# Double-buffered scatter indices and per-parity scatter semaphores in the expert dispatch

A Trainium2 kernel in raw Bass, reviewed for correctness before it was run.

## The reference

~~~python
import numpy as np
import jax
import jax.numpy as jnp
def _softmax(x, axis=-1):
    return jax.nn.softmax(x, axis=axis)
def _gelu(x):
    return jax.nn.gelu(x, approximate=True)
def _silu(x):
    return jax.nn.silu(x)
def _sigmoid(x):
    return jax.nn.sigmoid(x)
def _layernorm(x, axis=-1, eps=1e-05):
    m = jnp.mean(x, axis=axis, keepdims=True)
    v = jnp.var(x, axis=axis, keepdims=True)
    return (x - m) / jnp.sqrt(v + eps)
def _scatter_add(tgt, idx, src, axis=0):
    return tgt.at[idx].add(src)
def _segment_sum(src, seg, n):
    return jax.ops.segment_sum(src, seg, n)
kernel_name = 'mk_xattn_ffn_d2_seqx_r8_f35d84'
def setup_inputs(seed: int=0):
    np.random.seed(seed)
    _w = jnp.asarray
    def _rec_inputs():
        import jax
        import jax.numpy as jnp
        _rk = jax.random.key(seed)
        x = -0.0005207 + 1.001 * jax.random.normal(jax.random.fold_in(_rk, 1), (32, 128, 128), jnp.float32)
        _lenS = 128 - jax.random.randint(jax.random.fold_in(_rk, 7), (32,), 0, max(1, 128 // 4) + 1, jnp.int32)
        _lenS2 = 77 - jax.random.randint(jax.random.fold_in(_rk, 8), (32,), 0, max(1, 77 // 4) + 1, jnp.int32)
        _ctx_1024P = jax.random.normal(jax.random.fold_in(_rk, 11), (32, 16, 128), jnp.float32)
        _ctx_1024c = jax.random.dirichlet(jax.random.fold_in(_rk, 511), 0.3 * jnp.ones((16,), jnp.float32), (32, 77))
        _ctx_1024t = jnp.einsum('bsk,bkd->bsd', _ctx_1024c, _ctx_1024P)
        _ctx_1024t = _ctx_1024t * jax.lax.rsqrt(jnp.mean(jnp.square(_ctx_1024t)) + 1e-12) * 0.953939
        ctx_1024 = 2.81802e-05 + 1.00001 * (_ctx_1024t + 0.3 * jax.random.normal(jax.random.fold_in(_rk, 611), (32, 77, 128), jnp.float32))
        return (x, ctx_1024)
    x, ctx_1024 = _rec_inputs()
    def _L0_xattn_setup():
        import jax, jax.numpy as jnp
        import numpy as np
        E = 128
        H = 16
        D = E // H
        key = jax.random.key(seed)
        ks = jax.random.split(key, 12)
        B, Tq, Tk = (2, 128, 1024)
        s = 0.02
        return {'hidden_states': jax.random.normal(ks[0], (B, Tq, E), jnp.float32), 'key_value_states': jax.random.normal(ks[1], (B, Tk, E), jnp.float32), 'Wq': jax.random.normal(ks[2], (E, E), jnp.float32) * s, 'bq': jnp.zeros((E,), jnp.float32), 'Wk': jax.random.normal(ks[3], (E, E), jnp.float32) * s, 'bk': jnp.zeros((E,), jnp.float32), 'Wv': jax.random.normal(ks[4], (E, E), jnp.float32) * s, 'bv': jnp.zeros((E,), jnp.float32), 'Wo': jax.random.normal(ks[5], (E, E), jnp.float32) * s, 'bo': jnp.zeros((E,), jnp.float32), 'stride': 16}
    _L0_xattn_all = _L0_xattn_setup()
    _L0_xattn_in = {k: v for k, v in _L0_xattn_all.items() if k in ('Wq', 'bq', 'Wk', 'bk', 'Wv', 'bv', 'Wo', 'bo')}
    del _L0_xattn_all
    def _L0_ffn_setup():
        import jax, jax.numpy as jnp
        import numpy as np
        key = jax.random.key(seed)
        k1, k2, k3, k4 = jax.random.split(key, 4)
        B, T, M = (4, 256, 128)
        E, F = (16, 512)
        x = jax.random.normal(k1, (B, T, M), dtype=jnp.float32) * 0.02
        Wg = jax.random.normal(k2, (M, E), dtype=jnp.float32) * 0.02
        w1 = jax.random.normal(k3, (E, M, F), dtype=jnp.float32) * 0.02
        w2 = jax.random.normal(k4, (E, F, M), dtype=jnp.float32) * 0.02
        return {'x': x, 'Wg': Wg, 'w1': w1, 'w2': w2}
    _L0_ffn_all = _L0_ffn_setup()
    _L0_ffn_in = {k: v for k, v in _L0_ffn_all.items() if k in ('Wg', 'w1', 'w2')}
    del _L0_ffn_all
    def _L1_xattn_setup():
        import jax, jax.numpy as jnp
        import numpy as np
        B, T, D = (8, 256, 128)
        key = jax.random.key(seed)
        kq, kk, kv = jax.random.split(key, 3)
        return {'query': jax.random.normal(kq, (B, T, D), dtype=jnp.float32), 'key': jax.random.normal(kk, (B, T, D), dtype=jnp.float32), 'value': jax.random.normal(kv, (B, T, D), dtype=jnp.float32)}
    _L1_xattn_all = _L1_xattn_setup()
    _L1_xattn_in = {k: v for k, v in _L1_xattn_all.items() if k in ()}
    del _L1_xattn_all
    def _L1_ffn_setup():
        import jax, jax.numpy as jnp
        import numpy as np
        B, T, H = (2, 256, 128)
        I = 512
        HEADS = 4
        RET = 128
        NUM_EXPERTS = 512
        NUM_KEYS = 64
        K = 8
        key = jax.random.key(seed)
        ks = jax.random.split(key, 7)
        return {'hidden_states': jax.random.normal(ks[0], (B, T, H), jnp.float32), 'W_up': jax.random.normal(ks[1], (I, H), jnp.float32) * 0.02, 'W_down': jax.random.normal(ks[2], (H, I), jnp.float32) * 0.02, 'W_q': jax.random.normal(ks[3], (HEADS * RET, H), jnp.float32) * 0.02, 'keys': jax.random.normal(ks[4], (HEADS, NUM_KEYS, 2, RET // 2), jnp.float32) * 0.02, 'down_embed': jax.random.normal(ks[5], (NUM_EXPERTS, H), jnp.float32) * 0.02, 'up_embed': jax.random.normal(ks[6], (NUM_EXPERTS, H), jnp.float32) * 0.02}
    _L1_ffn_all = _L1_ffn_setup()
    _L1_ffn_in = {k: v for k, v in _L1_ffn_all.items() if k in ('W_up', 'W_down', 'W_q', 'keys', 'down_embed', 'up_embed')}
    del _L1_ffn_all
    return {'x': x, 'ctx_1024': ctx_1024, 'L0_xattn_Wq': _L0_xattn_in['Wq'], 'L0_xattn_bq': _L0_xattn_in['bq'], 'L0_xattn_Wk': _L0_xattn_in['Wk'], 'L0_xattn_bk': _L0_xattn_in['bk'], 'L0_xattn_Wv': _L0_xattn_in['Wv'], 'L0_xattn_bv': _L0_xattn_in['bv'], 'L0_xattn_Wo': _L0_xattn_in['Wo'], 'L0_xattn_bo': _L0_xattn_in['bo'], 'L0_ffn_Wg': _L0_ffn_in['Wg'], 'L0_ffn_w1': _L0_ffn_in['w1'], 'L0_ffn_w2': _L0_ffn_in['w2'], 'L1_ffn_W_up': _L1_ffn_in['W_up'], 'L1_ffn_W_down': _L1_ffn_in['W_down'], 'L1_ffn_W_q': _L1_ffn_in['W_q'], 'L1_ffn_keys': _L1_ffn_in['keys'], 'L1_ffn_down_embed': _L1_ffn_in['down_embed'], 'L1_ffn_up_embed': _L1_ffn_in['up_embed']}
def reference(x, ctx_1024, L0_xattn_Wq, L0_xattn_bq, L0_xattn_Wk, L0_xattn_bk, L0_xattn_Wv, L0_xattn_bv, L0_xattn_Wo, L0_xattn_bo, L0_ffn_Wg, L0_ffn_w1, L0_ffn_w2, L1_ffn_W_up, L1_ffn_W_down, L1_ffn_W_q, L1_ffn_keys, L1_ffn_down_embed, L1_ffn_up_embed):
    import jax
    import jax.numpy as jnp
    def _L0_xattn_ref(hidden_states, key_value_states, Wq, bq, Wk, bk, Wv, bv, Wo, bo, stride):
        import jax, jax.numpy as jnp
        import numpy as np
        E = 128
        H = 16
        D = E // H
        B, Tq, _ = hidden_states.shape
        Tk = key_value_states.shape[1]
        scaling = D ** (-0.5)
        Q = (hidden_states @ Wq.T + bq).reshape(B, Tq, H, D).transpose(0, 2, 1, 3)
        K = (key_value_states @ Wk.T + bk).reshape(B, Tk, H, D).transpose(0, 2, 1, 3)
        V = (key_value_states @ Wv.T + bv).reshape(B, Tk, H, D).transpose(0, 2, 1, 3)
        m = Tk // stride
        idx = jnp.arange(H)[:, None] + stride * jnp.arange(m)[None, :]
        gather = idx[None, :, :, None]
        Kg = jnp.take_along_axis(K, gather, axis=2)
        Vg = jnp.take_along_axis(V, gather, axis=2)
        scores = jnp.einsum('bhqd,bhkd->bhqk', Q, Kg) * scaling
        attn = jax.nn.softmax(scores, axis=-1)
        out = jnp.einsum('bhqk,bhkd->bhqd', attn, Vg)
        out = out.transpose(0, 2, 1, 3).reshape(B, Tq, E)
        return out @ Wo.T + bo
    def _L0_ffn_ref(x, Wg, w1, w2):
        import jax, jax.numpy as jnp
        import numpy as np
        d = x.shape[-1]
        xr = x.reshape(-1, d)
        S = xr.shape[0]
        E = Wg.shape[1]
        C = (S + E - 1) // E
        gate = jax.nn.softmax(xr @ Wg, axis=-1)
        idx = jnp.argmax(gate, axis=1)
        gates_s = jnp.take_along_axis(gate, idx[:, None], axis=1)[:, 0]
        onehot = jax.nn.one_hot(idx, E, dtype=jnp.int32)
        loc = jnp.sum((jnp.cumsum(onehot, axis=0) - 1) * onehot, axis=1)
        valid = loc < C
        loc_pad = jnp.minimum(loc, C)
        dispatched = jnp.zeros((E, C + 1, d), dtype=x.dtype).at[idx, loc_pad].set(xr)
        dispatched = dispatched[:, :C]
        h = jax.nn.relu(jnp.einsum('ecm,emf->ecf', dispatched, w1))
        expert_out = jnp.einsum('ecf,efm->ecm', h, w2)
        gathered = expert_out[idx, jnp.minimum(loc, C - 1)]
        combined = gathered * (gates_s * valid.astype(x.dtype))[:, None]
        return combined.reshape(x.shape)
    def _L1_xattn_ref(query, key, value):
        import jax, jax.numpy as jnp
        import numpy as np
        B, T, D = (8, 256, 128)
        d = query.shape[-1]
        scores = jnp.einsum('bqd,bkd->bqk', query, key) * d ** (-0.5)
        tril = jnp.tril(jnp.ones((query.shape[1], key.shape[1]), dtype=bool))
        scores = jnp.where(tril, scores, -jnp.inf)
        attn = jax.nn.softmax(scores, axis=-1)
        return jnp.einsum('bqk,bkd->bqd', attn, value)
    def _L1_ffn_ref(hidden_states, W_up, W_down, W_q, keys, down_embed, up_embed):
        import jax, jax.numpy as jnp
        import numpy as np
        B, T, H = (2, 256, 128)
        I = 512
        HEADS = 4
        RET = 128
        NUM_EXPERTS = 512
        NUM_KEYS = 64
        K = 8
        b, t, hd = hidden_states.shape
        h, nk, _, n = keys.shape
        q = jnp.einsum('btd,ed->bte', hidden_states, W_q)
        q = q.reshape(b, t, 2, h, n).transpose(2, 0, 1, 3, 4)
        sim = jnp.einsum('pbthn,hkpn->pbthk', q, keys)
        scores_xy, idx_xy = jax.lax.top_k(sim, K)
        sx, sy = (scores_xy[0], scores_xy[1])
        ix, iy = (idx_xy[0], idx_xy[1])
        all_scores = (sx[..., :, None] + sy[..., None, :]).reshape(b, t, h, K * K)
        all_idx = (ix[..., :, None] * nk + iy[..., None, :]).reshape(b, t, h, K * K)
        scores, pk = jax.lax.top_k(all_scores, K)
        indices = jnp.take_along_axis(all_idx, pk, axis=-1)
        de = down_embed[indices]
        ue = up_embed[indices]
        w = jax.nn.silu(jnp.einsum('btd,bthkd->bthk', hidden_states, de) * jax.nn.softmax(scores, axis=-1))
        experts_states = jnp.einsum('bthk,bthkd->btd', w, ue)
        dense = jnp.einsum('bti,di->btd', jax.nn.silu(jnp.einsum('btd,id->bti', hidden_states, W_up)), W_down)
        return dense + experts_states
    x = x + _L0_xattn_ref(_layernorm(x, axis=-1), ctx_1024, L0_xattn_Wq, L0_xattn_bq, L0_xattn_Wk, L0_xattn_bk, L0_xattn_Wv, L0_xattn_bv, L0_xattn_Wo, L0_xattn_bo, 16)
    x = x + _L0_ffn_ref(_layernorm(x, axis=-1), L0_ffn_Wg, L0_ffn_w1, L0_ffn_w2)
    x = x + _L1_xattn_ref(_layernorm(x, axis=-1), ctx_1024, ctx_1024)
    x = x + _L1_ffn_ref(_layernorm(x, axis=-1), L1_ffn_W_up, L1_ffn_W_down, L1_ffn_W_q, L1_ffn_keys, L1_ffn_down_embed, L1_ffn_up_embed)
    return x
_drawn_inputs = setup_inputs
def setup_inputs(seed=0):
    import zlib
    import numpy as np
    out = dict(_drawn_inputs(seed))
    spreads = {'L0_xattn_bq': (0.0, 0.8),
     'L0_xattn_bk': (0.0, 0.8),
     'L0_xattn_bv': (0.0, 0.401),
     'L0_xattn_bo': (0.0, 0.1)}
    factors = {'L0_xattn_Wq': 8.0,
     'L0_xattn_Wk': 8.0,
     'L0_ffn_Wg': 8.0,
     'L0_ffn_w1': 8.0,
     'L0_ffn_w2': 8.0,
     'L1_ffn_W_q': 8.0,
     'L1_ffn_keys': 8.0,
     'L1_ffn_down_embed': 8.0,
     'L1_ffn_up_embed': 7.226}
    for name, (base, spread) in spreads.items():
        noise = np.random.default_rng([zlib.crc32(name.encode()), seed]).standard_normal(out[name].shape)
        drawn = base * np.exp(spread * noise) if base else spread * noise
        out[name] = jnp.asarray(drawn.astype(out[name].dtype))
    for name, factor in factors.items():
        out[name] = (out[name] * factor).astype(out[name].dtype)
    return out
~~~

## The kernel before

This version failed with a data race:

~~~text
RaceCondition: Single-core race (core 0)
WRITE(scatter_row_sb) without proper synchronization with prior op READ(scatter_row_sb) that updates scattered0 to 16, but this WRITE only waited on scattered0 >= 0.
Prior Instruction I-471 :  PL DMACopy out=[dt.float32@slots_set:[[128, 8192], [1, 128]]] in=[dt.float32@xh0_sb_set:[[512, 128], [1, 128]], dt.uint32@scatter_row_sb_set:[[8, 128], [1, 1]], R[Pool_last_index_469]] queue=qPoolDynamic mode=Copy oob_is_err=True cce_op=AluOpType.bypass single_packet=False ant_dge_precooked=False  update:S[scattered0]+=16
Current Instruction I-537 :  PL TensorCopy wait:S[pool_steps]>=49 out=[dt.uint32@scatter_row_sb_set:[[8, 128], [1, 8]]] in=[dt.float32@row_f_sb_set:[[8, 128], [1, 8]]]  update:S[rows_ready]++1
~~~

Parts that the change does not touch are left out, as marked.

~~~python
from contextlib import ExitStack
import numpy as np
import concourse.bass as bass
from concourse import mybir
F32 = mybir.dt.float32
BF16 = mybir.dt.bfloat16
U32 = mybir.dt.uint32
ALU = mybir.AluOpType
ACT = mybir.ActivationFunctionType
AXX = mybir.AxisListType.X
P = 128
D = 128
NT = 32
BT = 4
TT = 2 * BT
NB = NT // BT
NI = NB // 2
TK = 77
HEADS_A = 16
DH = D // HEADS_A
KJ = TK // HEADS_A
KA = KJ * HEADS_A
NE = 16
CAP = NT * P // NE
F = 512
FC = F // P
NBUF = 4
HP = 4
NK = 64
TOP = 8
PE_N = 512
XI = PE_N // NK
LATE = 4
SUMS = TOP + (TOP - 1) * LATE
DENSE = XI * NK
WIDE = DENSE + SUMS
HD = 1
EPS = 1e-5
MASKED = -1e30
DUMP = NT * P
class Steps:
    def __init__(self, eng, sem):
        self.eng, self.sem, self.n = eng, sem, 0
    def turn(self):
        self.eng.sem_clear(self.sem)
        self.n = 0
    def mark(self, ins):
        ins.then_inc(self.sem, 1)
        self.n += 1
        return self.n
    def need(self, n):
        self.eng.wait_ge(self.sem, n)
    def __call__(self, ins):
        self.need(self.mark(ins))
def program(nc, a):
    with ExitStack() as ctx:
        def sb(name, shape, dt=F32):
            return ctx.enter_context(nc.sbuf_tensor(f"{name}_sb", shape, dt))
        def sem(name):
            return ctx.enter_context(nc.semaphore(name))
        bank = [ctx.enter_context(nc.psum_tensor(f"bank{n}", [P, 512], F32)) for n in range(8)]
        two = range(2)
        x_all = sb("x_all", [P, NT, D])
        ctx_nat = sb("ctx_nat", [TK, NT, D])
        ctx_t = sb("ctx_t", [P, NT, TK])
        ident = sb("ident", [P, P])
        head_mask = sb("head_mask", [P, KA])
        before = sb("before", [P, P], BF16)
        ones_bf = sb("ones_bf", [P, P], BF16)
        causal = sb("causal", [P, TK])
        expert_less = sb("expert_less", [P, NE])
        centre = sb("centre", [P, P])
        dump_row = sb("dump_row", [P, NT])
        minus_half = sb("minus_half", [P, TT])
        arena = sb("arena", [P, 4, HP * WIDE])
        vv = [arena[:, p, :].rearrange("p (h w) -> p h w", h=HP) for p in two]
        pp = [arena[:, 2 + p, :].rearrange("p (h w) -> p h w", h=HP) for p in two]
        zeros = arena[:, 2, 0:1024]
        he = [arena[:, 0, p * FC * CAP:(p + 1) * FC * CAP].rearrange("p (c s) -> p c s", c=FC) for p in two]
        xe = [arena[:, 1, b * CAP:(b + 1) * CAP].rearrange("p (s d) -> p s d", s=2) for b in range(NBUF)]
        xe_t = [arena[:, 1, (NBUF + p) * CAP:(NBUF + p + 1) * CAP] for p in two]
        ye = [arena[:, 1, (NBUF + 2 + p) * CAP:(NBUF + 3 + p) * CAP].rearrange("p (s d) -> p s d", s=2) for p in two]
        xh_t = [arena[:, 3, p * BT * P:(p + 1) * BT * P].rearrange("p (b t) -> p b t", b=BT) for p in two]
        wq = sb("wq", [P, D])
        wk_t = sb("wk_t", [P, D])
        wv_t = sb("wv_t", [P, D])
        wo_t = sb("wo_t", [P, D])
        bq = sb("bq", [P, 1])
        bk = sb("bk", [P, 1])
        bv = sb("bv", [P, 1])
        bo_rows = sb("bo_rows", [KA, D])
        wg = sb("wg", [P, NE])
        wg_c = sb("wg_c", [P, NE])
        bq_rows = sb("bq_rows", [P, P])
        w_up_t = sb("w_up_t", [P, F])
        w_down_t = sb("w_down_t", [P, FC, D])
        down_t = sb("down_t", [P, PE_N])
        up_e = sb("up_e", [P, FC, D])
        wq1 = sb("wq1", [P, HP, D])
        keys1 = sb("keys1", [P, HP, NK])
        z1 = sb("z1", [P, 2 * HP * NK])
        gate = sb("gate", [P, NT])
        gather_row = sb("gather_row", [P, NT])
        bn = sb("bn", [P, TT, 6])
        bn2 = sb("bn2", [P, TT, 6])
        mv, mv2 = sb("mv", [P, TT, 2]), sb("mv2", [P, TT, 2])
        ve, rstd, nm, nb, ve2, rstd2, nm2, nb2 = (sb(n, [P, TT]) for n in "ve rstd nm nb ve2 rstd2 nm2 nb2".split())
        xn = [sb(f"xn{p}", [P, BT, D]) for p in two]
        xn_t = [sb(f"xn_t{p}", [P, BT, P]) for p in two]
        km = [sb(f"km{p}", [P, BT, KA]) for p in two]
        vm = [sb(f"vm{p}", [P, BT, KA]) for p in two]
        gk = [sb(f"gk{p}", [P, BT, KA]) for p in two]
        uv = [sb(f"uv{p}", [KA, BT, D]) for p in two]
        smax = [sb(f"smax{p}", [P, BT * HEADS_A]) for p in two]
        ssum = [sb(f"ssum{p}", [P, BT * HEADS_A]) for p in two]
        attn = [sb(f"attn{p}", [P, BT, KA]) for p in two]
        attn_t = [sb(f"attn_t{p}", [KA, BT, P]) for p in two]
        xh = [sb(f"xh{p}", [P, BT, D]) for p in two]
        logit = sb("logit", [P, TT, NE])
        lmax = sb("lmax", [P, TT])
        lexp = sb("lexp", [P, TT, NE])
        lsum = sb("lsum", [P, TT])
        e_less = sb("e_less", [P, TT])
        onehot = sb("onehot", [P, TT, NE], BF16)
        oh_sums = sb("oh_sums", [P, BT, NE], BF16)
        carry = sb("carry", [P, NE], BF16)
        place = sb("place", [P, TT, NE])
        loc = sb("loc", [P, TT])
        valid = sb("valid", [P, TT])
        row_f = sb("row_f", [P, TT])
        scatter_row = sb("scatter_row", [P, TT], U32)
        w1 = [sb(f"w1_{b}", [P, F]) for b in range(NBUF)]
        w2 = [sb(f"w2_{b}", [P, FC, D]) for b in range(NBUF)]
        made_row = [sb(f"made_row{p}", [P, BT], U32) for p in two]
        yg = [sb(f"yg{p}", [P, BT, D]) for p in two]
        rows_of = [xh, yg]
        sc = [sb(f"sc{p}", [P, BT, TK]) for p in two]
        cmax = [sb(f"cmax{p}", [P, BT]) for p in two]
        csum = [sb(f"csum{p}", [P, BT]) for p in two]
        p_t = [sb(f"p_t{p}", [TK, BT, P]) for p in two]
        x3_t = sb("x3_t", [P, NT, P])
        first = [sb(f"first{p}", [P, HP, 3 * TOP]) for p in two]
        sim_y = [sb(f"sim_y{p}", [P, HP - 1, NK]) for p in two]
        picked = [sb(f"picked{p}", [P, HP, WIDE]) for p in two]
        xt = [sb(f"xt{p}", [P, P]) for p in two]
        h1 = [sb(f"h1{p}", [P, FC, P]) for p in two]
        near = [sb(f"near{p}", [P, HP, 3 * TOP]) for p in two]
        pair = [sb(f"pair{p}", [P, HP, SUMS]) for p in two]
        best = [sb(f"best{p}", [P, HP, TOP]) for p in two]
        bexp = [sb(f"bexp{p}", [P, HP, TOP]) for p in two]
        bsum = [sb(f"bsum{p}", [P, HP]) for p in two]
        w_t = [sb(f"w_t{p}", [P, FC, P]) for p in two]
        wts_kv, wts_a, wts_d, wts_z, ctx_in = map(sem, "wts_kv wts_a wts_d wts_z ctx_in".split())
        held = sem("held")
        consts, pool_steps, dve_steps = sem("consts"), sem("pool_steps"), sem("dve_steps")
        x_in = [sem(f"x_in{p}") for p in two]
        zeroed = sem("zeroed")
        z_mm, z_ready = sem("z_mm"), sem("z_ready")
        (stat1_ready, rstd1_ready, stat2_ready, rstd2_ready, xn_ready, xnt_mm, xnt_ready, kv_mm, km_ready, vm_ready, g_mm, g_ready, u_mm, u_ready,
         sc_mm, shift_ready, exp_ready, attn_ready, at_mm, at_ready, o_mm, x1_ready, xh_ready, xht_mm, xht_ready,
         lg_mm, lshift_ready, lexp_ready, oh_ready, carry_ready, loc_mm, loc_read, loc_ready, rows_ready, wg_mm, wg_ready) = map(sem, (
            "stat1_ready rstd1_ready stat2_ready rstd2_ready xn_ready xnt_mm xnt_ready kv_mm km_ready vm_ready g_mm g_ready u_mm u_ready "
            "sc_mm shift_ready exp_ready attn_ready at_mm at_ready o_mm x1_ready xh_ready xht_mm xht_ready "
            "lg_mm lshift_ready lexp_ready oh_ready carry_ready loc_mm loc_read loc_ready rows_ready wg_mm wg_ready").split())
        scattered = [sem(f"scattered{p}") for p in two]
        w_in = [sem(f"w_in{b}") for b in range(NBUF)]
        xe_in = [sem(f"xe_in{b}") for b in range(NBUF)]
        xet_mm, xet_ready, h_mm, h_lo, h_hi, y_mm, y_ready = map(sem, "xet_mm xet_ready h_mm h_lo h_hi y_mm y_ready".split())
        y_out = [sem(f"y_out{p}") for p in two]
        made_row_ready = sem("made_row_ready")
        gathered = [sem(f"gathered{p}") for p in two]
        (x2_ready, cstat2_ready, crstd2_ready, cstat3_ready, crstd3_ready, cxn_ready, cxnt_mm, cxnt_ready, csc_mm, cmax_ready, cexp_ready, cpt_mm,
         cpt_ready, co_mm, x3_ready) = map(sem, (
            "x2_ready cstat2_ready crstd2_ready cstat3_ready crstd3_ready cxn_ready cxnt_mm cxnt_ready csc_mm cmax_ready cexp_ready cpt_mm "
            "cpt_ready co_mm x3_ready").split())
        (down_mm, xt3_mm, xt3_ready, cxh_ready, sim_mm, sim_ready, score_mm, up_mm, h1_ready, near_ready, vv_ready,
         best_ready, own_ready, bexp_ready, norm_ready, pp_ready, picked_ready, weighed, silu_ready, tail_ready, wt_mm,
         out_mm, x4_ready) = map(sem, (
            "down_mm xt3_mm xt3_ready cxh_ready sim_mm sim_ready score_mm up_mm h1_ready near_ready vv_ready "
            "best_ready own_ready bexp_ready norm_ready pp_ready picked_ready weighed silu_ready tail_ready wt_mm "
            "out_mm x4_ready").split())
        xt_in = [sem(f"xt_in{p}") for p in two]
        wt_ready = [sem(f"wt_ready{p}") for p in two]
        def sims(p):
            return bank[4 * p + 1][:, :].rearrange("p (s h k) -> p s h k", s=2, h=HP)
        def top_y(p):
            return sims(p)[:, 0][:, :, 0:TOP]
        def most(p):
            return sims(p)[:, 0][:, :, TOP]
        stored = [sem(f"stored{p}") for p in two]
        block = ctx.enter_context(nc.Block())
        FIRST = 0
        def load_expert(eng, e, b):
            eng.dma_start(w1[b][:, :], a["w1"][bass.ds(e, 1), :, :].rearrange("o m f -> m (o f)")).then_inc(w_in[b], 16)
            eng.dma_start(w2[b][:, :, :], a["w2"][bass.ds(e, 1), :, :].rearrange("o (c f) m -> f (o c) m", c=FC)
                          ).then_inc(w_in[b], 16)
        x_rows = a["x"].rearrange("b t d -> t b d")
        out_rows = a["out"].rearrange("b t d -> t b d")
        def begin(eng, sems, by=1):
            for s in sems:
                eng.sem_inc(s, by)
        def hold(eng, s, value):
            eng.wait_ge(s, value)
            eng.sem_inc(held, 1)
        @block.sync
        def _(sp):
            begin(sp, (*x_in, *xe_in, *y_out, *xt_in), 16)
            def load_blocks(i):
                for p in two:
                    sp.wait_ge(x_in[p], 16 + 32 * i)
                    sp.dma_start(x_all[:, bass.ds(i * TT + p * BT, BT), :],
                                 x_rows[:, bass.ds(i * TT + p * BT, BT), :]).then_inc(x_in[p], 16)
                    sp.dma_start(ctx_t[:, bass.ds(i * TT + p * BT, BT), :],
                                 a["ctx_t"][:, bass.ds(i * TT + p * BT, BT), :]).then_inc(x_in[p], 16)
            load_blocks(0)
            load_blocks(1)
            sp.dma_start(wq1[:, :, :], a["w_q"].rearrange("(c q) d -> q c d", q=P)).then_inc(wts_z, 16)
            sp.dma_start(keys1[:, :, :], a["keys"]).then_inc(wts_z, 16)
            for b in range(NBUF):
                load_expert(sp, b, b)
            sp.dma_start(ctx_nat[:, :, :], a["ctx"].rearrange("b k d -> k b d")).then_inc(ctx_in, 16)
            for t, src in ((w_up_t[:, :], a["w_up_t"]), (w_down_t[:, :, :], a["w_down_t"].rearrange("(c i) d -> i c d", c=FC)),
                           (down_t[:, :], a["down_t"]), (up_e[:, :, :], a["up_e"].rearrange("(c i) d -> i c d", c=FC))):
                sp.dma_start(t, src).then_inc(wts_d, 16)
            with sp.Fori(2, NI) as i:
                load_blocks(i)
            for p in two:
                sp.wait_ge(scattered[p], 16 * BT * NI)
            def load_slots(i, b):
                sp.wait_ge(xe_in[b], 16 + 16 * i)
                sp.dma_start(xe[b][:, :, :],
                             a["slots"][bass.ds(i * NBUF * CAP + b * CAP, CAP), :].rearrange("(s p) d -> p s d", p=P)
                             ).then_inc(xe_in[b], 16)
            def experts(i, more):
                for b in range(NBUF):
                    if more:
                        sp.wait_ge(xet_mm, 1 + NBUF * i + b + 1)
                        load_slots(i + 1, b)
                    sp.wait_ge(y_ready, 1 + NBUF * i + b + 1)
                    sp.dma_start(a["made"][bass.ds(i * NBUF * CAP + b * CAP, CAP), :].rearrange("(s p) d -> p s d", p=P),
                                 ye[b % 2][:, :, :]).then_inc(y_out[b % 2], 16)
                    if more:
                        load_expert(sp, i * NBUF + NBUF + b, b)
            for b in range(NBUF):
                load_slots(0, b)
            with sp.Fori(0, NE // NBUF - 1) as i:
                experts(i, True)
            experts(NE // NBUF - 1, False)
            def load_d(i):
                for p in two:
                    sp.wait_ge(up_mm, 1 + 2 * i)
                    sp.wait_ge(xt_in[p], 16 + 16 * i)
                    sp.dma_start(xt[p][:, :], x3_t[:, bass.ds(i * 2 + p, 1), :].rearrange("d o t -> d (o t)")
                                 ).then_inc(xt_in[p], 16)
            def store_d(i):
                for p in two:
                    sp.wait_ge(x4_ready, 1 + 2 * i + p + 1)
                    sp.dma_start(out_rows[:, bass.ds(i * 2 + p, 1), :],
                                 x_all[:, bass.ds(i * 2 + p, 1), :]).then_inc(stored[p], 16)
            sp.wait_ge(xt3_ready, 1 + 2)
            load_d(0)
            load_d(1)
            sp.wait_ge(xt3_ready, 1 + NB)
            with sp.Fori(2, NT // 2) as i:
                load_d(i)
                store_d(i - 2)
            store_d(NT // 2 - 2)
            store_d(NT // 2 - 1)
            for p in two:
                sp.wait_ge(stored[p], 16 * (NT // 2))
        @block.gpsimd
        def _(pool):
            step = Steps(pool, pool_steps)
            step(pool.memset(ident[:, :], 0.0))
            step(pool.affine_select(out=ident[:, :], in_=ident[:, :], compare_op=ALU.not_equal, fill=1.0, base=0,
                                    pattern=[[-1, P]], channel_multiplier=1))
            hm = head_mask[:, :].rearrange("p (j h) -> p j h", j=KJ)
            step(pool.memset(head_mask[:, :], 1.0))
            step(pool.affine_select(out=hm, in_=hm, compare_op=ALU.is_ge, fill=0.0, base=0,
                                    pattern=[[0, KJ], [-DH, HEADS_A]], channel_multiplier=1))
            step(pool.affine_select(out=hm, in_=hm, compare_op=ALU.is_ge, fill=0.0, base=DH - 1,
                                    pattern=[[0, KJ], [DH, HEADS_A]], channel_multiplier=-1))
            step(pool.memset(minus_half[:, :], -0.5))
            step(pool.tensor_scalar(centre[:, :], ident[:, :], -1.0 / D, None, ALU.add))
            pool.nop().then_inc(consts, 1)
            step(pool.memset(before[:, :], 1.0))
            step(pool.affine_select(out=before[:, :], in_=before[:, :], compare_op=ALU.is_ge, fill=0.0, base=-1,
                                    pattern=[[1, P]], channel_multiplier=-1))
            step(pool.memset(ones_bf[:, :], 1.0))
            step(pool.memset(causal[:, :], 0.0))
            step(pool.affine_select(out=causal[:, :], in_=causal[:, :], compare_op=ALU.is_ge, fill=MASKED, base=0,
                                    pattern=[[-1, TK]], channel_multiplier=1))
            step(pool.iota(expert_less[:, :], [[1, NE]], -NE, 0, True))
            step(pool.iota(dump_row[:, :], [[P, NT]], DUMP, 1, True))
            step(pool.memset(carry[:, :], 0.0))
            pool.nop().then_inc(consts, 1)
            def root(ready, dst, src, less_mean, bias, done):
                pool.wait_ge(*ready)
                step(pool.tensor_tensor(dst, src, minus_half[:, :], ALU.pow))
                pool.tensor_tensor(bias, less_mean, dst, ALU.mult).then_inc(done, 1)
            def roots1(i):
                pool.wait_ge(stat1_ready, 2 * i + 2)
                if i:
                    pool.wait_ge(xn_ready, 2 * i)
                step(pool.tensor_scalar(ve[:, :], mv[:, :, 1], EPS, None, ALU.add))
                step(pool.tensor_tensor(rstd[:, :], ve[:, :], minus_half[:, :], ALU.pow))
                step(pool.tensor_tensor(nb[:, :], mv[:, :, 0], rstd[:, :], ALU.mult))
                pool.tensor_scalar(nb[:, :], nb[:, :], -1.0, None, ALU.mult).then_inc(rstd1_ready, 1)
            def roots2(i):
                pool.wait_ge(stat2_ready, 2 * i + 2)
                if i:
                    pool.wait_ge(xh_ready, 2 * i)
                step(pool.tensor_scalar(ve2[:, :], mv2[:, :, 1], EPS, None, ALU.add))
                step(pool.tensor_tensor(rstd2[:, :], ve2[:, :], minus_half[:, :], ALU.pow))
                step(pool.tensor_tensor(nb2[:, :], mv2[:, :, 0], rstd2[:, :], ALU.mult))
                pool.tensor_scalar(nb2[:, :], nb2[:, :], -1.0, None, ALU.mult).then_inc(rstd2_ready, 1)
            def counts(i):
                pool.wait_ge(oh_ready, i + 1)
                step(pool.tensor_tensor(oh_sums[:, :, :], onehot[:, 0:BT, :], onehot[:, BT:TT, :], ALU.add))
                step(pool.tensor_tensor(oh_sums[:, 0:2, :], oh_sums[:, 0:2, :], oh_sums[:, 2:4, :], ALU.add))
                step(pool.tensor_tensor(oh_sums[:, 0, :], oh_sums[:, 0, :], oh_sums[:, 1, :], ALU.add))
                pool.wait_ge(loc_mm, i + 1)
                pool.tensor_tensor(carry[:, :], carry[:, :], oh_sums[:, 0, :], ALU.add).then_inc(carry_ready, 1)
            def rows(i):
                tiles = slice(i * TT, i * TT + TT)
                pool.wait_ge(loc_ready, i + 1)
                pool.tensor_scalar(valid[:, :], loc[:, :], float(CAP), None, ALU.is_lt)
                step(pool.tensor_scalar(loc[:, :], loc[:, :], float(CAP - 1), None, ALU.min))
                step(pool.tensor_scalar(row_f[:, :], e_less[:, :], float(CAP), float(NE * CAP), ALU.mult, ALU.add))
                step(pool.tensor_tensor(gather_row[:, tiles], row_f[:, :], loc[:, :], ALU.add))
                step(pool.tensor_tensor(row_f[:, :], gather_row[:, tiles], dump_row[:, tiles], ALU.subtract))
                step(pool.tensor_tensor(row_f[:, :], row_f[:, :], valid[:, :], ALU.mult))
                step(pool.tensor_tensor(row_f[:, :], row_f[:, :], dump_row[:, tiles], ALU.add))
                pool.tensor_copy(scatter_row[:, :], row_f[:, :]).then_inc(rows_ready, 1)
            def scatters(i, p):
                pool.wait_ge(xh_ready, 2 * i + p + 1)
                hold(pool, rows_ready, i + 1)
                for t in range(BT):
                    pool.indirect_dma_start(out=a["slots"], out_offset=bass.IndirectOffsetOnAxis(
                        ap=scatter_row[:, p * BT + t:p * BT + t + 1], axis=0), in_=rows_of[i % 2][p][:, t, :], in_offset=None
                    ).then_inc(scattered[p], 16)
            roots1(0)
            step(pool.memset(zeros, 0.0))
            for n in range(4):
                pool.dma_start(a["slots"][n * 1024:(n + 1) * 1024, :].rearrange("(p r) d -> p (r d)", p=P),
                               zeros).then_inc(zeroed, 16)
            roots1(1)
            for i in range(NI):
                roots2(i)
                counts(i)
                rows(i)
                if i == 0:
                    pool.wait_ge(zeroed, 64)
                scatters(i, 0)
                if i + 2 < NI:
                    roots1(i + 2)
                scatters(i, 1)
            for p in two:
                pool.wait_ge(y_out[p], 16 + 16 * (NE // 2))
            def gathers(i, p, first=False):
                if not first:
                    pool.wait_ge(x2_ready, 2 * i + p)
                pool.tensor_copy(made_row[p][:, :], gather_row[:, bass.ds(i * TT + p * BT, BT)]).then_inc(made_row_ready, 1)
                hold(pool, made_row_ready, 2 * i + p + 1)
                for t in range(BT):
                    pool.indirect_dma_start(out=yg[p][:, t, :], out_offset=None, in_=a["made"],
                                            in_offset=bass.IndirectOffsetOnAxis(
                        ap=made_row[p][:, t:t + 1], axis=0)
                    ).then_inc(gathered[p], 16)
            def roots_c2(i):
                root((cstat2_ready, i + 1), rstd[:, :], ve[:, :], nm[:, :], nb[:, :], crstd2_ready)
            def roots_c3(i):
                root((cstat3_ready, i + 1), rstd2[:, :], ve2[:, :], nm2[:, :], nb2[:, :], crstd3_ready)
            for p in two:
                gathers(0, p, first=True)
            roots_c2(0)
            for p in two:
                gathers(1, p)
            with pool.Fori(0, NI - 2) as i:
                step.turn()
                gathers(i + 2, 0)
                roots_c2(i + 1)
                gathers(i + 2, 1)
                roots_c3(i)
            roots_c2(NI - 1)
            roots_c3(NI - 2)
            roots_c3(NI - 1)
            def sums(i, p):
                pool.wait_ge(near_ready, 2 * i + p + 1)
                pool.tensor_tensor(vv[p][:, 0:HP - 1, 0:DENSE].rearrange("p h (i j) -> p h i j", i=XI),
                                   near[p][:, 0:HP - 1, 2 * TOP:3 * TOP].unsqueeze(3).broadcast_to([P, HP - 1, XI, NK]),
                                   sim_y[p][:, :, :].unsqueeze(2).broadcast_to([P, HP - 1, XI, NK]),
                                   ALU.add).then_inc(vv_ready, 1)
            def weigh(i, p):
                pool.wait_ge(pp_ready, 2 * i + p + 1)
                pool.wait_ge(picked_ready, 1 + 2 * i + p + 1)
                pool.tensor_tensor(pp[p][:, :, :], pp[p][:, :, :], picked[p][:, :, :], ALU.mult).then_inc(weighed, 1)
            with pool.Fori(0, NT // 2) as i:
                sums(i, 0)
                sums(i, 1)
                weigh(i, 0)
                weigh(i, 1)
        @block.scalar
        def _(act):
            begin(act, (*wt_ready, xet_ready, cpt_ready, h1_ready, xt3_ready))
            for t, name in ((wk_t, "wk_t"), (wv_t, "wv_t")):
                act.dma_start(t[:, :], a[name]).then_inc(wts_kv, 16)
            for t, src in ((bk[:, :], a["bk"].rearrange("(e o) -> e o", o=1)), (bv[:, :], a["bv"].rearrange("(e o) -> e o", o=1))):
                act.dma_start(t, src).then_inc(wts_kv, 16)
            for t, src in ((wq[:, :], a["wq"]), (wo_t[:, :], a["wo_t"]), (bq[:, :], a["bq"].rearrange("(e o) -> e o", o=1)),
                           (wg[:, :], a["wg"]),
                           (bo_rows[:, :], a["bo"].rearrange("(o e) -> o e", o=1).broadcast_to([KA, D]))):
                act.dma_start(t, src).then_inc(wts_a, 16)
            def copy(done, dst, src):
                act.activation(dst, src, ACT.Copy).then_inc(done, 1)
            def normalise(i, p, dst, scale, bias, done):
                for t in range(BT):
                    ins = act.activation(dst[:, t, :], x_all[:, bass.ds(i * TT + p * BT + t, 1), :].rearrange("p o d -> p (o d)"),
                                         ACT.Identity, bias=bias[:, p * BT + t:p * BT + t + 1], scale=scale[:, p * BT + t:p * BT + t + 1])
                ins.then_inc(done, 1)
            def normalised(i, p):
                act.wait_ge(rstd1_ready, i + 1)
                if i:
                    act.wait_ge(xnt_mm, 2 * (i - 1) + p + 1)
                normalise(i, p, xn[p], rstd, nb, xn_ready)
            def tokens_out(i, p):
                act.wait_ge(xnt_mm, 2 * i + p + 1)
                if i:
                    act.wait_ge(sc_mm, 2 * (i - 1) + p + 1)
                copy(xnt_ready, xn_t[p][:, :, :], bank[2 + p][:, :].rearrange("p (b t) -> p b t", b=BT))
            def keys_out(i, p):
                act.wait_ge(g_mm, 2 * i + p + 1)
                if i:
                    act.wait_ge(sc_mm, 2 * (i - 1) + p + 1)
                copy(g_ready, gk[p][:, :, :], bank[p][:, 0:BT * KA].rearrange("p (b k) -> p b k", b=BT))
            def exps(i, p):
                act.wait_ge(shift_ready, 2 * i + p + 1)
                act.activation(attn[p][:, :, :], attn[p][:, :, :], ACT.Exp, scale=DH ** -0.5).then_inc(exp_ready, 1)
            def probabilities_out(i, p):
                act.wait_ge(at_mm, 2 * i + p + 1)
                if i:
                    act.wait_ge(o_mm, 2 * (i - 1) + p + 1)
                copy(at_ready, attn_t[p][:, :, :], bank[4 + p][0:KA, :].rearrange("p (b t) -> p b t", b=BT))
            def attended_out(i, p):
                act.wait_ge(xht_mm, 2 * i + p + 1)
                if i:
                    act.wait_ge(lg_mm, 2 * (i - 1) + p + 1)
                copy(xht_ready, xh_t[p], bank[6][:, :].rearrange("p (b t) -> p b t", b=BT))
            def slot_rows(i, p):
                act.wait_ge(rstd2_ready, i + 1)
                if i >= 2:
                    act.wait_ge(scattered[p], 16 * BT * (i - 1))
                normalise(i, p, rows_of[i % 2][p], rstd2, nb2, xh_ready)
            def choice_exps(i):
                act.wait_ge(lshift_ready, i + 1)
                act.activation(lexp[:, :, :], lexp[:, :, :], ACT.Exp).then_inc(lexp_ready, 1)
            def turn(i, j, more):
                exps(i, 0)
                if j is not None:
                    slot_rows(j, 1)
                probabilities_out(i, 0)
                exps(i, 1)
                probabilities_out(i, 1)
                attended_out(i, 0)
                if more:
                    normalised(i + 1, 0)
                    normalised(i + 1, 1)
                attended_out(i, 1)
                if j is not None:
                    choice_exps(j)
                if more:
                    keys_out(i + 1, 0)
                    tokens_out(i + 1, 0)
                    keys_out(i + 1, 1)
                slot_rows(i, 0)
                if more:
                    tokens_out(i + 1, 1)
            normalised(0, 0)
            normalised(0, 1)
            keys_out(0, 0)
            tokens_out(0, 0)
            keys_out(0, 1)
            tokens_out(0, 1)
            for i in range(NI):
                turn(i, i - 1 if i else None, i + 1 < NI)
            slot_rows(NI - 1, 1)
            choice_exps(NI - 1)
            with act.Fori(0, NE // NBUF) as i:
                def slots_out(b):
                    act.wait_ge(h_mm, 1 + NBUF * i + max(b - 1, 0))
                    act.wait_ge(xet_mm, 1 + NBUF * i + b + 1)
                    copy(xet_ready, xe_t[b % 2][:, :], bank[b % 2][:, 0:CAP])
                def relu_lo(b):
                    act.wait_ge(y_mm, 1 + NBUF * i + max(b - 1, 0))
                    act.wait_ge(h_mm, 1 + NBUF * i + b + 1)
                    act.activation(he[b % 2][:, 0:2, :], bank[2 + 2 * (b % 2)][:, :].rearrange("p (c s) -> p c s", c=2),
                                   ACT.Relu).then_inc(h_lo, 1)
                slots_out(0)
                slots_out(1)
                for b in range(NBUF):
                    relu_lo(b)
                    if b + 2 < NBUF:
                        slots_out(b + 2)
            def tokens(i):
                act.wait_ge(crstd2_ready, i + 1)
                for p in two:
                    normalise(i, p, xn[p], rstd, nb, cxn_ready)
            def last_tokens_out(j):
                for p in two:
                    act.wait_ge(xt3_mm, 2 * j + p + 1)
                    copy(xt3_ready, x3_t[:, bass.ds(j * TT + p * BT, BT), :],
                         bank[4 * p][:, :].rearrange("p (b t) -> p b t", b=BT))
            def turn(i, j, more):
                if i is not None:
                    for p in two:
                        act.wait_ge(cxnt_mm, 2 * i + p + 1)
                        copy(cxnt_ready, xn_t[p][:, :, :], bank[4 * p][:, :].rearrange("p (b t) -> p b t", b=BT))
                if i is not None:
                    for p in two:
                        act.wait_ge(cmax_ready, 2 * i + p + 1)
                        for t in range(BT):
                            ins = act.activation(sc[p][:, t, :], sc[p][:, t, :], ACT.Exp, bias=cmax[p][:, t:t + 1],
                                                 accum_out=csum[p][:, t:t + 1])
                        ins.then_inc(cexp_ready, 1)
                    for p in two:
                        act.wait_ge(cpt_mm, 2 * i + p + 1)
                        copy(cpt_ready, p_t[p][:, :, :], bank[4 * p + 2][0:TK, :].rearrange("p (b t) -> p b t", b=BT))
                if more:
                    tokens(i + 1)
                if j is not None:
                    last_tokens_out(j)
            tokens(0)
            turn(0, None, True)
            with act.Fori(1, NI - 1) as i:
                turn(i, i - 1, True)
            turn(NI - 1, NI - 2, False)
            def similarities(i, p):
                act.wait_ge(sim_mm, 2 * i + p + 1)
                if i is not FIRST:
# ... lines 540 to 873 left out
        def _(dve):
# ... lines 875 to 949 left out
            def choices(i):
# ... lines 951 to 953 left out
                if i:
                    dve.wait_ge(carry_ready, i)
                    dve.wait_ge(rows_ready, i)
                step(dve.tensor_reduce(lmax[:, :], lg, AXX, ALU.max))
                step(dve.tensor_tensor(logit[:, :, :], lg, lmax[:, :].unsqueeze(2).broadcast_to([P, TT, NE]), ALU.subtract))
# ... lines 959 to 969 left out
            def locations(i):
                dve.wait_ge(loc_mm, i + 1)
                dve.wait_ge(oh_ready, i + 1)
                if i:
                    dve.wait_ge(rows_ready, i)
                dve.tensor_tensor(place[:, :, :], onehot[:, :, :],
                                  bank[7][:, 256:256 + TT * NE].rearrange("p (b e) -> p b e", b=TT),
# ... lines 977 to 979 left out
            def gates(i):
                dve.wait_ge(lexp_ready, i + 1)
                step(dve.tensor_reduce(lsum[:, :], lexp[:, :, :], AXX, ALU.add))
                step(dve.reciprocal(lsum[:, :], lsum[:, :]))
                dve.wait_ge(rows_ready, i + 1)
                step(dve.tensor_tensor(gate[:, i * TT:i * TT + TT], lsum[:, :], valid[:, :], ALU.mult))
            def turn(i, j, more):
# ... lines 987 to 1199 left out
def kernel(**inputs):
# ... lines 1201 to 1215 left out
    args = {name: nc.dram_tensor(name, value.shape, F32, kind="ExternalInput").ap() for name, value in arrays.items()}
    args["out"] = nc.dram_tensor("out", (NT, P, D), F32, kind="ExternalOutput").ap()
    args["slots"] = nc.dram_tensor("slots", (DUMP + NT * P, D), F32, kind="Internal").ap()
    args["made"] = nc.dram_tensor("made", (NE * CAP, D), F32, kind="Internal").ap()
# ... lines 1220 to 1222 left out
~~~

## The change

The dispatch phase scatters normalised token rows into `slots`, using indices that GpSimd computes for each of four groups. The change gives the index tile two copies chosen by group parity, matching the existing alternation of `xh` and `yg`. It also splits the completion semaphores by parity and half. GpSimd and ScalarE can then wait for exactly the scatters that last used a buffer, while the neighbouring group's scatters stay in flight, and the sync engine waits for all four counters before it reads the slots.

~~~diff
--- before.py
+++ after.py
@@ -127,9 +127,9 @@
         place = sb("place", [P, TT, NE])
         loc = sb("loc", [P, TT])
         valid = sb("valid", [P, TT])
         row_f = sb("row_f", [P, TT])
-        scatter_row = sb("scatter_row", [P, TT], U32)
+        scatter_row = [sb(f"scatter_row{n}", [P, TT], U32) for n in two]
         w1 = [sb(f"w1_{b}", [P, F]) for b in range(NBUF)]
         w2 = [sb(f"w2_{b}", [P, FC, D]) for b in range(NBUF)]
         made_row = [sb(f"made_row{p}", [P, BT], U32) for p in two]
         yg = [sb(f"yg{p}", [P, BT, D]) for p in two]
@@ -161,9 +161,9 @@
          lg_mm, lshift_ready, lexp_ready, oh_ready, carry_ready, loc_mm, loc_read, loc_ready, rows_ready, wg_mm, wg_ready) = map(sem, (
             "stat1_ready rstd1_ready stat2_ready rstd2_ready xn_ready xnt_mm xnt_ready kv_mm km_ready vm_ready g_mm g_ready u_mm u_ready "
             "sc_mm shift_ready exp_ready attn_ready at_mm at_ready o_mm x1_ready xh_ready xht_mm xht_ready "
             "lg_mm lshift_ready lexp_ready oh_ready carry_ready loc_mm loc_read loc_ready rows_ready wg_mm wg_ready").split())
-        scattered = [sem(f"scattered{p}") for p in two]
+        scattered = [[sem(f"scattered{n}{p}") for p in two] for n in two]
         w_in = [sem(f"w_in{b}") for b in range(NBUF)]
         xe_in = [sem(f"xe_in{b}") for b in range(NBUF)]
         xet_mm, xet_ready, h_mm, h_lo, h_hi, y_mm, y_ready = map(sem, "xet_mm xet_ready h_mm h_lo h_hi y_mm y_ready".split())
         y_out = [sem(f"y_out{p}") for p in two]
@@ -223,10 +223,11 @@
                            (down_t[:, :], a["down_t"]), (up_e[:, :, :], a["up_e"].rearrange("(c i) d -> i c d", c=FC))):
                 sp.dma_start(t, src).then_inc(wts_d, 16)
             with sp.Fori(2, NI) as i:
                 load_blocks(i)
-            for p in two:
-                sp.wait_ge(scattered[p], 16 * BT * NI)
+            for n in two:
+                for p in two:
+                    sp.wait_ge(scattered[n][p], 16 * BT * (NI // 2))
             def load_slots(i, b):
                 sp.wait_ge(xe_in[b], 16 + 16 * i)
                 sp.dma_start(xe[b][:, :, :],
                              a["slots"][bass.ds(i * NBUF * CAP + b * CAP, CAP), :].rearrange("(s p) d -> p s d", p=P)
@@ -330,16 +331,19 @@
                 step(pool.tensor_tensor(gather_row[:, tiles], row_f[:, :], loc[:, :], ALU.add))
                 step(pool.tensor_tensor(row_f[:, :], gather_row[:, tiles], dump_row[:, tiles], ALU.subtract))
                 step(pool.tensor_tensor(row_f[:, :], row_f[:, :], valid[:, :], ALU.mult))
                 step(pool.tensor_tensor(row_f[:, :], row_f[:, :], dump_row[:, tiles], ALU.add))
-                pool.tensor_copy(scatter_row[:, :], row_f[:, :]).then_inc(rows_ready, 1)
+                if i >= 2:
+                    for p in two:
+                        pool.wait_ge(scattered[i % 2][p], 16 * BT * (i // 2))
+                pool.tensor_copy(scatter_row[i % 2][:, :], row_f[:, :]).then_inc(rows_ready, 1)
             def scatters(i, p):
                 pool.wait_ge(xh_ready, 2 * i + p + 1)
                 hold(pool, rows_ready, i + 1)
                 for t in range(BT):
                     pool.indirect_dma_start(out=a["slots"], out_offset=bass.IndirectOffsetOnAxis(
-                        ap=scatter_row[:, p * BT + t:p * BT + t + 1], axis=0), in_=rows_of[i % 2][p][:, t, :], in_offset=None
-                    ).then_inc(scattered[p], 16)
+                        ap=scatter_row[i % 2][:, p * BT + t:p * BT + t + 1], axis=0), in_=rows_of[i % 2][p][:, t, :], in_offset=None
+                    ).then_inc(scattered[i % 2][p], 16)
             roots1(0)
             step(pool.memset(zeros, 0.0))
             for n in range(4):
                 pool.dma_start(a["slots"][n * 1024:(n + 1) * 1024, :].rearrange("(p r) d -> p (r d)", p=P),
@@ -448,9 +452,9 @@
                 copy(xht_ready, xh_t[p], bank[6][:, :].rearrange("p (b t) -> p b t", b=BT))
             def slot_rows(i, p):
                 act.wait_ge(rstd2_ready, i + 1)
                 if i >= 2:
-                    act.wait_ge(scattered[p], 16 * BT * (i - 1))
+                    act.wait_ge(scattered[i % 2][p], 16 * BT * (i // 2))
                 normalise(i, p, rows_of[i % 2][p], rstd2, nb2, xh_ready)
             def choice_exps(i):
                 act.wait_ge(lshift_ready, i + 1)
                 act.activation(lexp[:, :, :], lexp[:, :, :], ACT.Exp).then_inc(lexp_ready, 1)
~~~

## The check

The check is the build for the chip, then a run in the instruction-level simulator with its race detector on. The run must end, and the outputs must be finite and agree with the reference within bounds. The ways it can end:

A. it passes
B. a data race: two accesses to the same memory (SBUF, PSUM or DRAM) that nothing orders, a PSUM bank conflict among them
C. a semaphore race: a wait that different increments can meet, or an increment or clear that is not ordered with a wait and can change what the wait sees
D. deadlock or hang: instructions wait on each other for ever, whether the build finds the cycle, the simulator stops, or the run times out
E. NaN or inf turns up in an output or on the way
F. wrong values: finite, but they differ from the reference by more than the check allows
G. a read of memory that was never written or still holds another tile's data, or an access out of bounds
H. the build refuses the kernel: no space, an operand or instruction that the hardware rules do not allow, or a check of the builder such as low-precision accumulation
I. the chip stops the program with an error

## The review, before the run

Constants: NT=32, BT=4, TT=8, so NI=4 and the groups are i=0..3.

**The reported race.** In the failing run `pool_steps` stood at 49. The steps add up as 15 constants, 3 `roots1(0)`, 1 zeros, 3 `roots1(1)`, 3+3+6 for group 0, 3 `roots1(2)` and 3+3+6 for group 1. So the failing write was the `tensor_copy` of `rows(1)`, overwriting indices that `scatters(0, 0)` was still reading. That write now goes to `scatter_row[1]`, which no earlier DMA has read.

**Reuse of `scatter_row`.** `rows(2)` rewrites copy 0 and `rows(3)` rewrites copy 1. Both first wait `scattered[i % 2][p] >= 16 * BT * (i // 2)`, which is 64, for both p. One call of `scatters` issues four DMAs of 16, so 64 means all four are done. The next increments on that pair come from `scatters(i, p)`, later in the same GpSimd stream. No other DMA can fill the count early.

**Reuse of `xh` and `yg` as scatter sources.** `slot_rows(2, p)` waits for `scattered[0][p] >= 64` and `slot_rows(3, p)` for `scattered[1][p] >= 64`. The next increments come from `scatters(i, p)`, which waits for `xh_ready >= 2*i+p+1`. That count is raised only after the ScalarE wait has passed. The old single semaphore let group 1 completions mix into the count that group 2 waited for; the parity split removes this.

**Final wait.** Each `scattered[n][p]` gets 64 from group n and 64 from group n+2. The sync engine waits for `16 * BT * (NI // 2)` = 128 on all four before `load_slots`, so every write to `slots` is covered.

**Later use of `yg`.** `gathers(0, p, first=True)` overwrites `yg` after `y_out[p] >= 144`, the initial 16 plus eight stores of 16. Those stores are issued by the sync engine after its scatter waits. The order is transitive but complete.

**Index read after write.** `hold(pool, rows_ready, i + 1)` stands before each group of indirect DMAs. The index slice uses the same parity as the write.

**Other tiles in `rows`.** `row_f`, `loc`, `valid` and `gather_row` keep their old ordering. The failing run got through these writes for groups 0 and 1, including `valid` against its read in `gates(0)`. Groups 2 and 3 repeat the pattern.

**Deadlock.** The new GpSimd waits concern DMAs issued earlier in its own stream, so they cannot depend on the blocked instruction. `roots2`, `counts` and the ScalarE order are unchanged. The failing run had already gone past `scatters(0, 1)` and `roots1(2)`, so the cross-engine pattern turns at least once.

**WAW on `slots`.** Scatters of one group, and those of neighbouring groups, run without waits for each other, as before. Valid tokens have distinct `gather_row` values and dropped tokens have distinct `dump_row` values. The eight scatters of group 0 were not reported, although their two halves used different semaphores. Zero filling is ordered by `zeroed >= 64`.

**Space and names.** SBUF grows by 32 bytes per partition on roughly 200 KiB, below the roughly 208 KiB that the Trainium skill's SBUF page gives as usable. Semaphores rise by two to about 118. The new names are unique. Every visible use of `scattered` and `scatter_row` is converted.

**Values.** The index arithmetic is unchanged and exact in fp32, with values up to 8191. Rows of `slots` below 4096 are zeroed or scattered, and the dump rows are never loaded.

**Least trust.** The place that deserves least trust is everything after `rows(1)`. The earlier run stopped there, so expert, causal-attention and product-key phases have no evidence from this failure, and much of their code is not shown. A second unordered reuse there is the main remaining risk.

Chances: A 0.73, B 0.12, C 0.04, D 0.03, E 0.01, F 0.04, G 0.01, H 0.02, I 0.00.

Forecast: A.

## The result

The version passed the check. It also gave the right result on a Trainium2 chip.

## Why

The earlier run fixes the starting point. The race was between a write to `scatter_row` that had waited only for `pool_steps` at 49 and a scatter from `xh0` whose completion no wait had covered. Counting `step` calls from the top of the GpSimd block gives:

- 15 for the constants, 3 for `roots1(0)`, 1 for the zeros and 3 for `roots1(1)`;
- 12 for group 0;
- 3 for `roots1(2)`;
- 12 for group 1.

The total is 49. The write was therefore the closing `tensor_copy` of `rows(1)`, and the reader was one of the DMAs of `scatters(0, 0)`.

**Index tile.** Group 1 now writes `scatter_row[1]`, which no earlier DMA reads. Groups 2 and 3 reuse the two copies. Before the write they run `pool.wait_ge(scattered[i % 2][p], 16 * BT * (i // 2))` for both halves.

For i = 2 and i = 3 the value is 64, which is exactly four DMAs of 16. Each index copy serves both halves, so waiting for only p = 0 would have left the other half's four reads open. Two copies without any wait would only have moved the race from `rows(1)` to `rows(2)` (not run).

**No borrowed counts.** With n as the parity, `scattered[n][p]` receives increments from groups n and n+2 only. The DMAs of group n+2 stand after the wait in the GpSimd stream, so 64 can only mean that the earlier group is complete.

**Scatter sources.** `slot_rows(i, p)` rewrites `rows_of[i % 2][p]` after the same count. The DMAs of `scatters(i, p)` follow `pool.wait_ge(xh_ready, 2 * i + p + 1)`, and `xh_ready` reaches that value only through this `slot_rows`. No later increment can arrive early.

In the old form one semaphore per half served all groups. For i = 2 the wait for 64 could have been met by a mix of increments from groups 0 and 1. The earlier run stopped before that wait could matter, so whether it would have been reported is not settled.

**Values that had to change together.** The final sync wait is `16 * BT * (NI // 2)` = 128 on each of four semaphores, and each receives 64 from two groups. Keeping `16 * BT * NI` = 256 would never have been met.

Keeping `16 * BT * (i - 1)` in `slot_rows` would have asked for 128 at i = 3. On ScalarE that wait stands before the `normalise` that raises `xh_ready`. On GpSimd, `scatters(3, 0)` waits for `xh_ready` at 7 before it issues the DMAs that bring the missing 64. ScalarE would have waited for those DMAs, and GpSimd for ScalarE (not run).

**No new cycle.** Both new GpSimd waits concern DMAs issued earlier in the same stream. `rows_ready` still rises once per group, so the DVE waits on it keep their values.

**Writes to `slots`.** The scatters of one group, and those of neighbouring groups, are not ordered among themselves; those of groups 0 and 2, and of 1 and 3, now are, by the waits in `rows`. `dump_row` is `DUMP` plus 128 times the tile plus the partition, so dropped tokens have distinct rows. Valid tokens have distinct expert and location pairs if `loc` is right, and the matching output supports that. The tool text prints the scatter destination as an access over rows of 128 floats without the indices. How the detector compares two such scatters is not settled.

The pass also covers the later phases, for which the earlier failure gave no evidence. Which waits there carry the order is not explained by these runs.

## On a chip

A simulator pass does not show every order in which DMA engines may finish; the Trainium skill's page "DMA: Bandwidth & Descriptors" says the engines of one DMA finish independently and only the full count means that all data landed. By the code, the new waits ask for full totals of 64 or 128 on semaphores that no later scatter can raise before the wait passes. The right result on a Trainium2 chip agrees with that but does not try every timing.

## The review in hindsight

The forecast was right. The step that decided it was locating the failing write by counting `pool_steps` to 49, and then showing for the index tile that "The next increments on that pair come from `scatters(i, p)`, later in the same GpSimd stream", and for the scatter sources that those increments wait for `xh_ready`. That closes the data race and the semaphore race together, because the count of 64 has only one possible source. The final wait was checked with its real value, 128 on four semaphores.

The deadlock paragraph has one weak support. It says of the failing run that "the cross-engine pattern turns at least once", but that run stopped in `rows(1)`. The new waits in `rows` begin at i = 2, and the changed ScalarE wait also stands under `if i >= 2`. The earlier run therefore exercised none of them.

The first half of the argument, that the GpSimd waits concern DMAs issued earlier in the same stream, holds without it. The ScalarE wait needed its own line: at i = 2 or 3 it stands after `act.wait_ge(rstd2_ready, i + 1)`, and `roots2(i)` raises that count after `scatters(i - 2, p)` in the GpSimd stream, so the DMAs it waits for have already been issued.

## What to carry to other kernels

When a buffer read by DMAs becomes two copies, find every trip that reuses a copy and check that the write is ordered after all DMAs of the last use, as here by waits, including those of every half that shares the copy. When a completion semaphore is split, recompute each wait value from what that semaphore alone receives, the final one included; a value left from the shared form can be out of reach. Show also that no increment from a later use can arrive before all the increments that the wait counts have landed, since DMAs in flight on one semaphore can fill each other's count.
